# A change to a kernel

A Trainium2 kernel in Tile for eight cores. Each change is traced through the code before it is run; then its result is given, and at the end why.

## The inputs

From the reference program:

~~~python
kernel_name = 'mk_seq_preln_d1_jaxref_r4_24bb2b'
~~~

The reference program's inputs, by name, type and shape, before any split over the cores:

~~~text
L0_attn_x: bfloat16 [2, 2048, 256]
L0_attn_Wq: bfloat16 [256, 256]
L0_attn_Wk: bfloat16 [64, 256]
L0_attn_Wv: bfloat16 [64, 256]
L0_attn_Wg: bfloat16 [64, 256]
L0_attn_Wo: bfloat16 [256, 256]
L0_attn_q_gain: bfloat16 [16]
L0_attn_lambda_param: bfloat16 [16]
L0_ffn_gate_w: bfloat16 [16, 256]
L0_ffn_gate_b: bfloat16 [16]
L0_ffn_We1: bfloat16 [16, 256, 128]
L0_ffn_be1: bfloat16 [16, 128]
L0_ffn_We2: bfloat16 [16, 128, 256]
L0_ffn_be2: bfloat16 [16, 256]
L0_ffn_We3: bfloat16 [16, 256, 128]
L0_ffn_be3: bfloat16 [16, 128]
L0_ffn_ws1: bfloat16 [256, 256]
L0_ffn_bs1: bfloat16 [256]
L0_ffn_ws2: bfloat16 [256, 256]
L0_ffn_bs2: bfloat16 [256]
L0_ffn_ws3: bfloat16 [256, 256]
L0_ffn_bs3: bfloat16 [256]
~~~

## The kernel

This version passes the check below. Parts that the changes do not touch are left out, as marked.

~~~python
import math
import ml_dtypes
import numpy as np
import concourse.bass as bass
from concourse import mybir
from concourse.kernels.custom_comms.mesh import (
    tile_mesh_allgather_device,
    tile_mesh_alltoall_device,
)
F = mybir.dt.float32
B = mybir.dt.bfloat16
AF = mybir.ActivationFunctionType
ALU = mybir.AluOpType
AX = mybir.AxisListType
RG = [list(range(8))]
S = 2048
D = 256
NT = S // 128
NE = 16
EPS_F = 1.1920928955078125e-07
def input_shard_spec():
    heads = ("core_a", "core_b")
    return {
        "L0_attn_x": ("hbm", None, None),
        "L0_attn_Wq": (heads, None),
        "L0_attn_Wk": (heads, None),
        "L0_attn_Wv": (heads, None),
        "L0_attn_Wg": (heads, None),
        "L0_attn_q_gain": (heads,),
        "L0_attn_lambda_param": (heads,),
    }
def _tables():
    bf = ml_dtypes.bfloat16
    angles = (np.arange(0, 16, 2, dtype=np.float32) / np.float32(16)) * np.float32(math.pi)
# ... lines 35 to 40 left out
    ss = np.concatenate([sin, -sin], 1).reshape(NT, 128, 16).transpose(1, 0, 2)
    rot = np.stack([cc, ss], 2).astype(np.float32)
    k = np.arange(128)
    ident = np.eye(128, dtype=np.float32)
    cmask = np.where(k[:, None] <= k[None, :], np.float32(3e38), np.float32(0))
# ... lines 46 to 54 left out
    for p in range(128):
        q = p % 32
        km[p, 0] = 1.0 if (q < 8 or q == 16) else 0.0
        km[p, 1] = 1.0 if (8 <= q < 16 or q == 17) else 0.0
    return dict(sel=sel.astype(bf), rot=np.ascontiguousarray(rot), cst=cst, iblk=iblk.astype(bf), km=km)
def kernel(tc, ins, outs):
    nc = tc.nc
    out = outs[0]
    T = {k: nc.inline_tensor(v, name="tbl_" + k) for k, v in _tables().items()}
    x = ins["L0_attn_x"]
    I32 = mybir.dt.int32
    SC = 1.0 / math.sqrt(8.0)
    ISSUE = object()
    def rsqrt(pool, xin, shape, nm):
        y = pool.tile(shape, F, name=nm + "y")
        a = pool.tile(shape, F, name=nm + "a")
        nc.vector.tensor_scalar(a[:].bitcast(I32), xin[:].bitcast(I32), 1, None, op0=ALU.logical_shift_right)
        nc.vector.tensor_scalar(y[:].bitcast(I32), a[:].bitcast(I32), -1.0, float(0x5F3759DF), op0=ALU.mult, op1=ALU.add)
        for _ in range(2):
            nc.vector.tensor_tensor(a[:], y[:], y[:], op=ALU.mult)
            nc.vector.scalar_tensor_tensor(a[:], a[:], -0.5, xin[:], op0=ALU.mult, op1=ALU.mult)
            nc.vector.scalar_tensor_tensor(y[:], a[:], 1.5, y[:], op0=ALU.add, op1=ALU.mult)
        return y
    with (
        tc.sbuf_pool(name="const", bufs=1) as cp,
        tc.sbuf_pool(name="work", bufs=2) as wp,
        tc.sbuf_pool(name="ppool", bufs=12) as pp,
        tc.psum_pool(name="ps_s", bufs=3) as ps_s,
        tc.psum_pool(name="ps_m", bufs=1) as ps_m,
        tc.tile_pool(name="dram", bufs=1, space=bass.MemoryType.DRAM) as dp,
    ):
        pvbank = ps_m.tile([128, 512], F, name="pvbank")
        mbank = ps_m.tile([128, 512], F, name="mbank")
        turn = {"now": 0}
        def behind(inst, prev):
            if prev is not None:
                tc.add_manual_dep(
                    inst.ins,
                    prev.ins.name,
                    mybir.DependencyInfo(mybir.DependencyClass.NoSync, mybir.DependencyReason.DATA),
                    reason="issue order",
                )
        marks = {}
        def stile(name):
            return ps_s.tile([128, 1024], F, name=name, tag="s")
        class Part:
            def __init__(self, lo, count):
                self.lo, self.count = lo, count
            def f(self, a=0, b=None):
                hi = self.lo + (self.count if b is None else b)
                return mbank[:, 128 * (self.lo + a) : 128 * hi]
            def b(self, a=0, b=None):
                return self.f(a, b).bitcast(B)
        class Filler:
            def __init__(self, gen):
                self.gen, self.open, self.dead = gen, False, False
                self.go(None)
            def go(self, part):
                try:
                    v = self.gen.send(part)
                except StopIteration:
                    self.dead, self.open = True, False
                    return
                self.open = v is None
                if v is not None:
                    self.lo, self.hi, self.wait, self.rank = v
        wall = cp.tile([112, D], B, name="wall")
        xt = [cp.tile([128, 4, D], B, name=f"x{g}") for g in range(4)]
        nc.sync.dma_start(out=xt[0][:, 0:2, :], in_=x[0, 0:256, :].rearrange("(t p) d -> p t d", p=128))
        nc.scalar.dma_start(out=wall[64:80, :], in_=ins["L0_attn_Wk"][:, :])
        nc.sync.dma_start(out=wall[0:64, :], in_=ins["L0_attn_Wq"][:, :])
        nc.scalar.dma_start(out=wall[80:96, :], in_=ins["L0_attn_Wv"][:, :])
        nc.sync.dma_start(out=wall[96:112, :], in_=ins["L0_attn_Wg"][:, :])
        warm = cp.tile([1, 2], F, name="warm")
        nc.vector.memset(warm[:], 1.0)
        nc.scalar.activation(warm[:, 1:2], warm[:, 0:1], AF.Sqrt)
        cst = cp.tile([128, 256], B, name="cst")
        ident = cst[:, 0:128]
        cmask = cst[:, 128:256]
        nc.gpsimd.memset(ident, 0.0)
        nc.gpsimd.affine_select(out=ident, in_=ident, compare_op=ALU.not_equal, fill=1.0, base=0, pattern=[[-1, 128]], channel_multiplier=1)
        grow = cp.tile([1, 4], B, name="grow")
        nc.gpsimd.dma_start(out=grow[:], in_=ins["L0_attn_q_gain"][:].rearrange("(o h) -> o h", o=1))
        rot = cp.tile([128, NT, 2, 16], F, name="rot")
        nc.gpsimd.dma_start(out=rot[:], in_=T["rot"][:, :, :, :])
        nc.sync.dma_start(out=xt[0][:, 2:4, :], in_=x[0, 256:512, :].rearrange("(t p) d -> p t d", p=128))
        gl = cp.tile([128, 24], B, name="gl")
        nc.sync.dma_start(out=gl[:, 0:4], in_=ins["L0_attn_q_gain"][:].partition_broadcast(128))
        nc.sync.dma_start(out=gl[:, 4:8], in_=ins["L0_attn_lambda_param"][:].partition_broadcast(128))
        km = cp.tile([128, 2], F, name="km")
        nc.sync.dma_start(out=km[:], in_=T["km"][:, :])
        for g in range(1, 4):
            nc.sync.dma_start(out=xt[g][:], in_=x[0, 512 * g : 512 * g + 512, :].rearrange("(t p) d -> p t d", p=128))
        pid = nc.sync.partition_id()
        rof = (pid // 2) * 64
        ystage = []
        for g in range(4):
            t = cp.tile([128, 4, 128], B, name=f"yst{g}")
            nc.sync.dma_start(
                out=t[:, :, 64:128],
                in_=x[0, 512 * g : 512 * g + 512, bass.ds(rof, 64)].rearrange("(t p) d -> p t d", p=128),
            )
            ystage.append(t)
        we1 = cp.tile([128, 18, 2, 128], B, name="we1")
        we3 = cp.tile([128, 18, 2, 128], B, name="we3")
        we2 = cp.tile([128, 18, D], B, name="we2")
        lr1 = cp.tile([128, 18, 128], B, name="lr1")
        lr3 = cp.tile([128, 18, 128], B, name="lr3")
        won = cp.tile([128, 2, D], B, name="won")
        nc.sync.dma_start(out=won[:], in_=ins["L0_attn_Wo"][:, :].rearrange("(c n) k -> n c k", c=2))
        woi = cp.tile([128, 4, D], B, name="woi")
        nc.sync.dma_start(out=woi[64:128, :, :], in_=T["iblk"][:, :, :])
        gwn = cp.tile([16, D], B, name="gwn")
        nc.sync.dma_start(out=gwn[:], in_=ins["L0_ffn_gate_w"][:, :])
        for wt, lr, a, s in ((we1, lr1, "L0_ffn_We1", "L0_ffn_ws1"), (we3, lr3, "L0_ffn_We3", "L0_ffn_ws3")):
            for c in range(2):
                nc.sync.dma_start(out=wt[:, 0:16, c, :], in_=ins[a][:, 128 * c : 128 * c + 128, :].rearrange("e d i -> d e i"))
                nc.sync.dma_start(out=wt[:, 16:18, c, :], in_=ins[s][128 * c : 128 * c + 128, :].rearrange("d (e i) -> d e i", e=2))
            nc.sync.dma_start(out=lr[:, 0:16, :], in_=ins[a][:, 255, :].partition_broadcast(128))
            nc.sync.dma_start(out=lr[:, 16:18, :], in_=ins[s][255, :].rearrange("(e i) -> e i", e=2).partition_broadcast(128))
        nc.sync.dma_start(out=we2[:, 0:16, :], in_=ins["L0_ffn_We2"][:, :, :].rearrange("e i d -> i e d"))
        nc.sync.dma_start(out=we2[:, 16:18, :], in_=ins["L0_ffn_ws2"][:, :].rearrange("(e i) d -> i e d", e=2))
        sel = cp.tile([16, 16, 128], B, name="sel")
        nc.sync.dma_start(out=sel[:], in_=T["sel"][:, :, :])
        be2 = cp.tile([17, D], B, name="be2")
        nc.sync.dma_start(out=be2[0:16, :], in_=ins["L0_ffn_be2"][:, :])
        nc.sync.dma_start(out=be2[16:17, :], in_=ins["L0_ffn_bs2"][:].rearrange("(o d) -> o d", o=1))
        nc.sync.dma_start(out=gl[:, 8:24], in_=ins["L0_ffn_gate_b"][:].partition_broadcast(128))
        wT = cp.tile([128, 2, 112], B, name="wT")
        def proj_weights():
            pw = stile("pw")[:, 0:256].bitcast(B)
            for c in range(2):
                nc.tensor.transpose(pw[:, 128 * c : 128 * c + 112], wall[:, 128 * c : 128 * c + 128], ident[0:112, 0:112])
            nc.vector.tensor_copy(wT[:], pw[:, 0:256].rearrange("p (c o) -> p c o", c=2)[:, :, 0:112])
        gain5 = cp.tile([128, 5], F, name="gain5")
        nc.vector.memset(gain5[:], 1.0)
        nc.vector.tensor_copy(gain5[:, 0:4], gl[:, 0:4])
        lam8 = cp.tile([128, 8], F, name="lam8")
        nc.vector.memset(lam8[:], 1.0)
        nc.vector.tensor_copy(lam8[:, 4:8], gl[:, 4:8])
        QT, KA, KB, V = [], [], [], []
        qtoks, ktoks = [], []
        negmax = cp.tile([128, NT, 4, 2], B, name="negmax")
        nc.gpsimd.memset(negmax[:], 0.0)
        for g in range(4):
            qtok = cp.tile([128, 4, 128], B, name=f"qtok{g}")
            ktok = cp.tile([128, 4, 128], B, name=f"ktok{g}")
            vt = cp.tile([128, 4, 2, 9], B, name=f"v{g}")
            nc.gpsimd.memset(qtok[:], 0.0)
            nc.gpsimd.memset(ktok[:], 0.0)
            nc.gpsimd.memset(ktok[:].rearrange("p t (h r) -> p t h r", h=4)[:, :, :, 16:18], 1.0)
            nc.gpsimd.memset(vt[:, :, :, 8:9], 1.0)
            qtoks.append(qtok)
            ktoks.append(ktok)
            V.append(vt)
            if g == 0:
                nc.gpsimd.memset(cmask, 3e38)
                nc.gpsimd.affine_select(
                    out=cmask, in_=cmask, compare_op=ALU.is_ge, fill=0.0, base=0, pattern=[[1, 128]], channel_multiplier=-1
                )
            QT.append(cp.tile([128, 512], B, name=f"QT{g}"))
            KA.append(cp.tile([128, 512], B, name=f"KA{g}"))
            KB.append(cp.tile([128, 512], B, name=f"KB{g}"))
        def prologue(g, t0, nt, first, qk_only=None):
            xg = xt[g]
            qtok, ktok = qk_only or (qtoks[g], ktoks[g])
            nm = f"{g}_{t0}"
            xT = wp.tile([128, 2, 4, 128], B, name="xT")
            qk = wp.tile([128, 4, 112], F, name="qk")
            sq = wp.tile([128, 4, 80], F, name="sq")
            st = wp.tile([128, 4, 6], F, name="st")
            mv = wp.tile([128, 4, 2], F, name="mv")
            us = range(0, nt, 2)
            xc = wp.tile([128, 4, D], B, name="xc")
            for t in range(nt):
                bn = nc.vector.bn_stats(st[:, t, :], xg[:, t0 + t, :])
                if not first and not qk_only:
                    behind(bn, marks.get("kb"))
            for t in range(nt):
                nc.vector.bn_aggr(mv[:, t, :], st[:, t, :])
                nc.vector.tensor_scalar(xc[:, t, :], xg[:, t0 + t, :], mv[:, t, 0:1], None, op0=ALU.subtract)
            q = yield 2 * len(us), 2 * len(us), 0, 1
            pxs = []
            for u in us:
                px = stile(f"px{nm}")[:, 0:256].bitcast(B) if first else q.b(u, u + 2)
                for i in range(2):
                    for c in range(2):
                        o = (c * 2 + i) * 128
                        nc.tensor.transpose(px[:, o : o + 128], xc[:, u + i, 128 * c : 128 * c + 128], ident)
                pxs.append(px)
            yield None
            for u, px in zip(us, pxs):
                nc.vector.tensor_copy(xT[:, :, u : u + 2, :], px.rearrange("p (c t n) -> p c t n", c=2, t=2))
            q = yield 2 * len(us), 2 * len(us), 0, 1
            pqs = []
            for u in us:
                pq = stile(f"pq{nm}")[:, 0:256] if first else q.f(u, u + 2)
                pqv = pq[:, 0:224].rearrange("p (t o) -> p t o", t=2)
                for i in range(2):
                    for c in range(2):
                        nc.tensor.matmul(pqv[:, i, :], xT[:, c, u + i, :], wT[:, c, :], start=(c == 0), stop=(c == 1))
                pqs.append(pqv)
            yield None
            for u, pqv in zip(us, pqs):
                if first:
                    nc.scalar.activation(sq[:, u : u + 2, :], pqv[:, :, 0:80], AF.Square)
                    nc.scalar.copy(qk[:, u : u + 2, :], pqv)
                else:
                    nc.vector.tensor_copy(qk[:, u : u + 2, :], pqv)
            if not first:
                nc.gpsimd.tensor_tensor(sq[:, 0:nt, :], qk[:, 0:nt, 0:80], qk[:, 0:nt, 0:80], op=ALU.mult)
            qa = wp.tile([128, 4, 5, 16], F, name="qa")
            qb = wp.tile([128, 4, 5, 16], F, name="qb")
            qv = qk[:, 0:nt, 0:80].rearrange("p t (h r) -> p t h r", h=5)
            rt = rot[:, 4 * g + t0 : 4 * g + t0 + nt, :, :]
            cs = rt[:, :, 0, :].unsqueeze(2).broadcast_to([128, nt, 5, 16])
            sn = rt[:, :, 1, :].unsqueeze(2)
            vr = wp.tile([128, nt, 6], F, name=f"vr{nt}")
            ss = wp.tile([128, nt, 5], F, name=f"ss{nt}")
            nc.vector.tensor_scalar(vr[:, :, 5:6], mv[:, 0:nt, 1:2], 1e-5, None, op0=ALU.add)
            nc.vector.tensor_reduce(ss[:], sq[:, 0:nt, :].rearrange("p t (h r) -> p t h r", h=5), axis=AX.X, op=ALU.add)
            nc.vector.scalar_tensor_tensor(vr[:, :, 0:5], vr[:, :, 5:6].broadcast_to([128, nt, 5]), 16 * EPS_F, ss[:], op0=ALU.mult, op1=ALU.add)
            re = nc.vector if first and t0 == 0 else nc.gpsimd
            if first:
                sr = wp.tile([128, nt, 6], F, name=f"sr{nt}")
                nc.scalar.activation(sr[:], vr[:], AF.Sqrt)
            re.tensor_tensor(qa[:, 0:nt], qv, cs, op=ALU.mult)
            re.tensor_tensor(qb[:, 0:nt, :, 0:8], qv[:, :, :, 8:16], sn[:, :, :, 0:8].broadcast_to([128, nt, 5, 8]), op=ALU.mult)
            re.tensor_tensor(qb[:, 0:nt, :, 8:16], qv[:, :, :, 0:8], sn[:, :, :, 8:16].broadcast_to([128, nt, 5, 8]), op=ALU.mult)
            re.tensor_tensor(qa[:, 0:nt], qa[:, 0:nt], qb[:, 0:nt], op=ALU.add)
            if first:
                rr = wp.tile([128, nt, 6], F, name=f"rs{nt}")
                nc.vector.reciprocal(rr[:], sr[:])
            else:
                rr = rsqrt(wp, vr, [128, nt, 6], f"rr{nt}")
            rg = wp.tile([128, nt, 5], F, name=f"rg{nt}")
            nc.vector.scalar_tensor_tensor(rg[:], rr[:, :, 0:5], 4.0, gain5[:].unsqueeze(1).broadcast_to([128, nt, 5]), op0=ALU.mult, op1=ALU.mult)
            qd = qtok[:, t0 : t0 + nt, :].rearrange("p t (h r) -> p t h r", h=4)[:, :, :, 0:16]
            kd = ktok[:, t0 : t0 + nt, :].rearrange("p t (h r) -> p t h r", h=4)[:, :, :, 0:16]
            nc.vector.tensor_tensor(qd, qa[:, 0:nt, 0:4, :], rg[:, :, 0:4].unsqueeze(3).broadcast_to([128, nt, 4, 16]), op=ALU.mult)
            nc.vector.tensor_tensor(
                kd, qa[:, 0:nt, 4:5, :].broadcast_to([128, nt, 4, 16]), rg[:, :, 4:5].unsqueeze(3).broadcast_to([128, nt, 4, 16]), op=ALU.mult
            )
            if not qk_only:
                vg = wp.tile([128, nt, 32], F, name=f"vg{nt}")
                nc.vector.tensor_tensor(vg[:], qk[:, 0:nt, 80:112], rr[:, :, 5:6].broadcast_to([128, nt, 32]), op=ALU.mult)
            q = yield 2 * len(us), 2 * len(us), 0 if first else 2, 1
            pks = []
            for u in us:
                pk = stile(f"pk{nm}")[:, 0:256].bitcast(B) if first else q.b(u, u + 2)
                for i in range(2):
                    nc.tensor.transpose(pk[:, 128 * i : 128 * i + 128], qtok[:, t0 + u + i, :], ident)
                    nc.tensor.transpose(pk[:, 256 + 128 * i : 384 + 128 * i], ktok[:, t0 + u + i, :], ident)
                pks.append(pk)
            yield None
            for u, pk in zip(us, pks):
                o = 128 * (t0 + u)
                nc.vector.tensor_copy(QT[g][:, o : o + 256], pk[:, 0:256])
                nc.vector.tensor_scalar(KA[g][:, o : o + 256], pk[:, 256:512], km[:, 0:1], None, op0=ALU.mult)
                marks["kb"] = nc.vector.tensor_scalar(KB[g][:, o : o + 256], pk[:, 256:512], km[:, 1:2], None, op0=ALU.mult)
            if qk_only:
                return
            eg = wp.tile([128, nt, 16], F, name=f"eg{nt}")
            nc.scalar.activation(eg[:], vg[:, :, 16:32], AF.Tanh, scale=0.5)
            for c in range(2):
                nc.vector.scalar_tensor_tensor(
                    V[g][:, t0 : t0 + nt, c, 0:8], eg[:, :, 8 * c : 8 * c + 8], 1.0, vg[:, :, 8 * c : 8 * c + 8], op0=ALU.add, op1=ALU.mult
                )
        def row_maxima():
            mask = cp.tile([128, 128], F, name="rmask")
            nc.gpsimd.memset(mask[:], 3e38)
            nc.gpsimd.affine_select(
                out=mask[:], in_=mask[:], compare_op=ALU.is_ge, fill=-3e38, base=0, pattern=[[-1, 128]], channel_multiplier=1
            )
            toks = [cp.tile([128, 4, 128], B, name=f"rtok{i}") for i in range(2)]
            for tk in toks:
                nc.gpsimd.memset(tk[:], 0.0)
            proj_weights()
            for g in range(4):
                f = Filler(prologue(g, 0, 4, False, toks))
                while not f.dead:
                    f.go(None if f.open else Part(0, 4))
            for i in range(NT):
                g, nb = i // 4, i // 4 + 1
                pm = wp.tile([128, 8, 5], F, name="rpm")
                nc.vector.memset(pm[:], -3e38)
                for h in range(4):
                    for c in range(2):
                        for b in range(nb):
                            w = 512 if b < g else 128 * (i % 4 + 1)
                            ps = stile("rmx")
                            nc.tensor.matmul(
                                ps[:, 0:w],
                                QT[g][32 * h : 32 * h + 32, 128 * (i % 4) : 128 * (i % 4) + 128],
                                (KA, KB)[c][b][32 * h : 32 * h + 32, 0:w],
                                start=True,
                                stop=True,
                                tile_position=(32 * h, 0),
                            )
                            o = 2 * h + c
                            if b == g:
                                dg = wp.tile([128, 128], F, name="rdg")
                                nc.vector.tensor_tensor(dg[:], ps[:, w - 128 : w], mask[:], op=ALU.min)
                                nc.vector.tensor_reduce(pm[:, o, 4:5], dg[:], axis=AX.X, op=ALU.max)
                                w -= 128
                            if w:
                                nc.vector.tensor_reduce(pm[:, o, b : b + 1], ps[:, 0:w], axis=AX.X, op=ALU.max)
                nc.vector.tensor_reduce(negmax[:, i].rearrange("p h c -> p (h c)"), pm[:], axis=AX.X, op=ALU.max, negate=True)
        snds = {}
        def geom(ci, j):
            q0 = 256 * ci
            qlo = max(q0, 128 * j)
            return q0, qlo, q0 + 256 - qlo
        def qk_mm(ci, j):
            q0, qlo, w = geom(ci, j)
            g = q0 // 512
            kk = slice((j % 4) * 128, (j % 4) * 128 + 128)
            qs = slice(qlo - 512 * g, qlo - 512 * g + w)
            ss = [ps_s.tile([128, 2, 512], F, name=f"s_{ci}_{j}_{hp}", tag="s") for hp in range(2)]
            for c in range(2):
                K = (KA if c == 0 else KB)[j // 4]
                for h in (2, 3, 0, 1):
                    nc.tensor.matmul(
                        ss[h // 2][:, h % 2, c * w : c * w + w],
                        K[32 * h : 32 * h + 32, kk],
                        QT[g][32 * h : 32 * h + 32, qs],
                        start=True,
                        stop=True,
                        tile_position=(32 * h, 0),
                    )
            return ss
        def exp_mask(ci, j, hp, ss):
            q0, qlo, w = geom(ci, j)
            p = pp.tile([128, 2, 512], B, name=f"p_{ci}_{j}_{hp}", tag="p")
            nc.scalar.activation(p[:, :, 0 : 2 * w], ss[hp][:, :, 0 : 2 * w], AF.Exp, scale=SC)
            if 128 * j >= q0:
                pm = p[:, :, 0 : 2 * w].rearrange("p b (c w) -> p b c w", c=2)
                for b in range(2):
                    nc.vector.tensor_tensor(
                        pm[:, b, :, 0:128], pm[:, b, :, 0:128], cmask.unsqueeze(1).broadcast_to([128, 2, 128]), op=ALU.min
                    )
            return p
        def pv_mm(ci, j, ps, pvv):
            q0, qlo, w = geom(ci, j)
            for h in range(4):
# ... lines 400 to 412 left out
        def finish_chunk(ci, pvv):
            g, t0 = ci // 2, 2 * (ci % 2)
            rec = wp.tile([128, 2, 8, 1], F, name="rec")
            nc.vector.reciprocal(rec[:], pvv[:, :, :, 8:9])
            nc.vector.tensor_tensor(rec[:, :, :, 0], rec[:, :, :, 0], lam8[:].unsqueeze(1).broadcast_to([128, 2, 8]), op=ALU.mult)
            a = wp.tile([128, 2, 8, 8], F, name="a")
# ... lines 419 to 427 left out
            if ci < 6:
                if ci % 2 == 0:
                    snds[g] = cp.tile([128, 8, 64], B, name=f"snd{ci}")
# ... lines 431 to 435 left out
            else:
                sd = cp.tile([128, 8, 32], B, name=f"snd{ci}")
                nc.vector.tensor_copy(sd[:].rearrange("p s t -> p (s t)"), py[:, 0:256])
                f, hb = ci - 3, 32
            rcv = cp.tile([128, 8, hb], B, name=f"rcv{ci}")
            tile_mesh_alltoall_device(tc, rcv[:], sd[:], replica_groups=RG, stream="yx")
            rcvs[f] = rcv
        W = {}
        def weights():
            lg = cp.tile([16, 1], F, name="lg")
            behind(nc.vector.tensor_copy(lg[:], gwn[:, 255:256]), marks["kb"])
            gwc = cp.tile([16, D], B, name="gwc")
            nc.vector.tensor_scalar(gwc[:], gwn[:], lg[:], None, op0=ALU.subtract)
            gT = cp.tile([128, 2, 16], B, name="gT")
            W["gT"] = gT
            W["gb"] = cp.tile([128, 16], F, name="gb")
# ... lines 452 to 483 left out
        def ffn(f, last):
# ... lines 485 to 501 left out
            x2 = wp.tile([n, D], F, name=f"x2{n}")
            st = wp.tile([n, 6], F, name=f"st2{n}")
# ... lines 504 to 508 left out
            mv = wp.tile([n, 2], F, name=f"mv2{n}")
            nc.vector.bn_aggr(mv[:], st[:])
            ve = wp.tile([n, 1], F, name=f"ve2{n}")
            nc.vector.tensor_scalar(ve[:], mv[:, 1:2], 1e-5, None, op0=ALU.add)
            rs = rsqrt(wp, ve, [n, 1], f"rs{n}")
            xn = wp.tile([n, D], B, name=f"xn2{n}")
# ... lines 515 to 521 left out
            xT = wp.tile([128, 2, n], B, name=f"xT2{n}")
# ... lines 523 to 528 left out
            mx = wp.tile([n, 1], F, name=f"mx{n}")
            nc.vector.tensor_reduce(mx[:], pg[0:n, 0:16], axis=AX.X, op=ALU.max, negate=True)
            lg = pg[0:n, 0:16]
            if not last:
                lg = wp.tile([n, 16], F, name=f"lg{n}")
                nc.vector.tensor_copy(lg[:], pg[0:n, 0:16])
                lg = lg[:]
            hT = wp.tile([128, 18, n], B, name=f"hT{n}")
            cT = wp.tile([17, n], B, name=f"cT{n}")
            def gate():
                ex = wp.tile([n, 16], F, name=f"ex{n}")
                se = wp.tile([n, 1], F, name=f"se{n}")
                nc.scalar.activation(ex[:], lg, AF.Exp, bias=mx[:], accum_out=se[:])
                ri = wp.tile([n, 1], F, name=f"ri{n}")
                nc.vector.reciprocal(ri[:], se[:])
                og = wp.tile([n, 16], F, name=f"og{n}")
                sc = wp.tile([n, 16], F, name=f"sc{n}")
# ... lines 546 to 548 left out
                pm = wp.tile([n, 4, 2], F, name=f"pm{n}")
                nc.vector.tensor_reduce(pm[:], sv, axis=AX.X, op=ALU.max)
                gs = wp.tile([n, 4, 2], F, name=f"gs{n}")
                nc.vector.tensor_reduce(gs[:], sv, axis=AX.X, op=ALU.add)
                cr = wp.tile([n, 4, 1], F, name=f"cr{n}")
                nc.vector.tensor_tensor(cr[:], pm[:, :, 0:1], pm[:, :, 1:2], op=ALU.add)
                nc.vector.tensor_tensor(cr[:], cr[:], gs[:, :, 0:1], op=ALU.max)
                g8 = wp.tile([n, 8], F, name=f"g8{n}")
                nc.vector.memset(g8[:, 4:8], -1e30)
                nc.vector.tensor_tensor(g8[:, 0:4].unsqueeze(2), cr[:], gs[:, :, 1:2], op=ALU.max)
                t8 = wp.tile([n, 8], F, name=f"t8{n}")
                nc.vector.max(t8[:], g8[:])
                kp = wp.tile([n, 4], F, name=f"kp{n}")
                nc.vector.tensor_scalar(kp[:], g8[:, 0:4], t8[:, 1:2], -1e30, op0=ALU.is_lt, op1=ALU.mult)
                sm = wp.tile([n, 16], F, name=f"sm{n}")
# ... lines 564 to 569 left out
                s8 = wp.tile([n, 8], F, name=f"s8{n}")
                nc.vector.max(s8[:], sm[:])
                cb = wp.tile([n, 17], B, name=f"cb{n}")
                nc.vector.memset(cb[:, 16:17], 0.5)
                nc.vector.scalar_tensor_tensor(cb[:, 0:16], sm[:], s8[:, 1:2], og[:], op0=ALU.is_ge, op1=ALU.mult)
                return cb
            def up(e0, ne, ph):
                for a, wt in enumerate((we1, we3)):
                    for e in range(ne):
                        for c in range(2):
                            nc.tensor.matmul(ph[a][:, e * n : e * n + n], wt[:, e0 + e, c, :], xT[:, c, :], start=(c == 0), stop=(c == 1))
            def post(e0, ne, ph):
                w = ne * n
                he = wp.tile([128, 512], F, name="he")
                nc.scalar.activation(he[:, 0:w], ph[0], AF.Tanh, scale=0.5)
                hu = wp.tile([128, 512], B, name="hu")
                nc.vector.scalar_tensor_tensor(hu[:, 0:w], he[:, 0:w], 1.0, ph[0], op0=ALU.add, op1=ALU.mult)
                nc.vector.tensor_tensor(hT[:, e0 : e0 + ne, :].rearrange("p e t -> p (e t)"), hu[:, 0:w], ph[1], op=ALU.mult)
            def down(po, a, b):
                if a == 0:
                    nc.tensor.matmul(po[0:n, 0:D], cT[:], be2[:], start=True, stop=False)
                for e in range(a, b):
                    nc.tensor.matmul(po[0:n, 0:D], hT[:, e, :], we2[:, e, :], start=(e == a and a > 0), stop=(e == b - 1))
            if last:
                cb = gate()
                big = [ps_s.tile([128, 2, 512], F, name=f"sf_{e0}", tag="s") for e0 in range(2)]
# ... lines 596 to 600 left out
                for e0, ne, ph in batches:
                    w = ne * n
                    he = wp.tile([128, 512], F, name="he")
# ... lines 604 to 612 left out
                cbig = ps_s.tile([128, 16, n], F, name="cbig", tag="s")
# ... lines 614 to 620 left out
            else:
# ... lines 622 to 624 left out
                cbb = wp.tile([128, 16, n], B, name=f"cbb{n}")
# ... lines 626 to 630 left out
                t_gate = turn["now"]
                def comb(lo, hi):
                    for e in range(lo, hi, 2):
                        h = hT[:, e : e + 2, :].rearrange("p e t -> p (e t)")
                        eng = nc.gpsimd if n == 128 else nc.vector
                        eng.tensor_tensor(h, h, cbb[:, e : e + 2, :].rearrange("p e t -> p (e t)"), op=ALU.mult)
# ... lines 637 to 639 left out
                while True:
                    now = turn["now"]
                    if t_comb is None and now >= t_gate + 3:
# ... lines 643 to 647 left out
                        cd = dp.tile([16, n], B, name=f"cd{nm}")
                        nc.sync.dma_start(out=cd[:], in_=cT[0:16, :])
                        nc.sync.dma_start(out=cbb[:], in_=cd[:].partition_broadcast(128))
                        t_comb = turn["now"] + 2
                    elif done >= parts[0][1]:
# ... lines 653 to 657 left out
                        if b == 18:
                            break
                        nc.vector.tensor_tensor(x2[:], po[0:n, 0:D], x2[:], op=ALU.add)
                    elif e0 < 18:
                        q = yield 2, 4, 0, 4
                        ne = min(q.count // 2 * k, 18 - e0)
                        h = q.count // 2
                        ph = [q.f(0, h)[:, 0 : ne * n], q.f(h, 2 * h)[:, 0 : ne * n]]
# ... lines 666 to 668 left out
                        e0 += ne
                    else:
                        yield 0, 0, 0, 4
                        yield None
                    if t_comb is not None and turn["now"] >= t_comb and done < e0:
                        hi = e0 if e0 == 18 else e0 // 2 * 2
                        comb(done, min(hi, 16))
                        done = hi
            ot = cp.tile([n, D], B, name=f"ot{nm}")
            nc.vector.tensor_tensor(ot[:], po[0:n, 0:D], x2[:], op=ALU.add)
            al = cp.tile([n, 8, D], B, name=f"al{nm}")
            tile_mesh_allgather_device(tc, al[:], ot[:], "R p f -> S p R f", replica_groups=RG, stream="out")
            for b in range(2):
                nc.sync.dma_start(
                    out=out[b, q0 : q0 + C, :].rearrange("(r t) d -> t r d", r=8),
                    in_=al[hb * b : hb * b + hb, :, :],
                )
        units = [(ci, j) for ci in range(8) for j in range(2 * ci + 2)]
        pvs = {}
        def do_pv(u):
            ci, j, ps = u
            if ci not in pvs:
                pv = pvbank[:, 256 * (ci % 2) : 256 * (ci % 2) + 256]
                nc.vector.memset(pv[:, 0:144], 0.0)
                pvs[ci] = pv[:, 0:144].rearrange("p (q h v) -> p q h v", q=2, h=8)
            pv_mm(ci, j, ps, pvs[ci])
            if j == 2 * ci + 1:
                return finish_chunk(ci, pvs[ci])
        active = []
        def close_parts():
            turn["now"] += 1
            for f in active:
                if f.open:
                    f.go(None)
            active[:] = [f for f in active if not f.dead]
        def open_parts():
            used = 0
            for f in sorted(active, key=lambda f: f.rank):
                if f.wait > 0:
                    f.wait -= 1
                elif f.lo <= 4 - used:
                    n = min(f.hi, 4 - used)
                    n = 2 if n == 3 else n
                    part = Part(used, n)
                    used += n
                    f.go(part)
            active[:] = [f for f in active if not f.dead]
        def run_all():
            while active:
                close_parts()
                open_parts()
        gsq = cp.tile([1, 5], F, name="gsq")
        gflag = cp.tile([1, 1], I32, name="gflag")
        nc.vector.tensor_tensor(gsq[:, 0:4], grow[:], grow[:], op=ALU.mult)
        nc.vector.tensor_reduce(gsq[:, 4:5], gsq[:, 0:4], axis=AX.X, op=ALU.max)
        nc.vector.tensor_scalar(gflag[:], gsq[:, 4:5], 100.0, None, op0=ALU.is_gt)
        big_gain = nc.values_load(
            gflag[0:1, 0:1], engines=[mybir.EngineType.PE, mybir.EngineType.DVE, mybir.EngineType.Pool], min_val=0, max_val=1
        )
        with tc.If(big_gain != 0):
            row_maxima()
        for g in range(4):
            nc.gpsimd.tensor_copy(qtoks[g][:].rearrange("p t (h r) -> p t h r", h=4)[:, :, :, 16:18], negmax[:, 4 * g : 4 * g + 4])
        plan = {
            3: [weights],
            9: [lambda: ffn(0, False), lambda: prologue(2, 0, 4, False)],
            23: [lambda: ffn(1, False)],
            30: [lambda: prologue(3, 0, 4, False)],
            45: [lambda: ffn(2, False)],
            59: [lambda: ffn(3, False)],
        }
        with tc.manual_schedule(engines={mybir.EngineType.PE, mybir.EngineType.Activation}):
            active += [Filler(prologue(0, 0, 2, True)), Filler(prologue(0, 2, 2, True))]
            open_parts()
            proj_weights()
            run_all()
            pend = None
            s_next = qk_mm(*units[0])
            active.append(Filler(prologue(1, 0, 4, False)))
            open_parts()
            for ui, (ci, j) in enumerate(units):
                cur = s_next
                p0 = exp_mask(ci, j, 0, cur)
                close_parts()
                if ui + 1 < len(units):
                    s_next = qk_mm(*units[ui + 1])
                if pend is not None:
                    fin = do_pv(pend)
                    if fin is not None:
                        active.append(Filler(fin))
                for fac in plan.get(ui, []):
                    active.append(Filler(fac()))
                open_parts()
                p1 = exp_mask(ci, j, 1, cur)
                pend = (ci, j, [p0, p1])
            active.append(Filler(do_pv(pend)))
            run_all()
            active.append(Filler(ffn(4, True)))
            run_all()
~~~

## The check

Each version is built for the chip and then run in the instruction-level simulator with its race detector on. The run must end, and the outputs must be finite and agree with the reference within bounds. A version can fail by a data race, a semaphore race, a deadlock, NaN or inf, wrong values, a read of memory that it has not written, or a refusal by the build. The simulator fills memory that was never written with NaN and refuses most reads of bytes that still belong to an earlier tile. Tile gives a tile its slot at its first write; tiles of one tag take their slots in the order in which the code first writes them, while other ready work may be reordered; a deadlock over slots is found when the kernel is built.

## Change 1, to the kernel above

~~~diff
--- before.py
+++ after.py
@@ -78,7 +78,7 @@
     with (
         tc.sbuf_pool(name="const", bufs=1) as cp,
         tc.sbuf_pool(name="work", bufs=2) as wp,
-        tc.sbuf_pool(name="ppool", bufs=12) as pp,
+        tc.sbuf_pool(name="ppool", bufs=10) as pp,
         tc.psum_pool(name="ps_s", bufs=3) as ps_s,
         tc.psum_pool(name="ps_m", bufs=1) as ps_m,
         tc.tile_pool(name="dram", bufs=1, space=bass.MemoryType.DRAM) as dp,
@@ -121,6 +121,8 @@
         wall = cp.tile([112, D], B, name="wall")
         xt = [cp.tile([128, 4, D], B, name=f"x{g}") for g in range(4)]
         nc.sync.dma_start(out=xt[0][:, 0:2, :], in_=x[0, 0:256, :].rearrange("(t p) d -> p t d", p=128))
+        gl = cp.tile([128, 24], B, name="gl")
+        nc.scalar.dma_start(out=gl[:, 0:4], in_=ins["L0_attn_q_gain"][:].partition_broadcast(128))
         nc.scalar.dma_start(out=wall[64:80, :], in_=ins["L0_attn_Wk"][:, :])
         nc.sync.dma_start(out=wall[0:64, :], in_=ins["L0_attn_Wq"][:, :])
         nc.scalar.dma_start(out=wall[80:96, :], in_=ins["L0_attn_Wv"][:, :])
@@ -133,13 +135,11 @@
         cmask = cst[:, 128:256]
         nc.gpsimd.memset(ident, 0.0)
         nc.gpsimd.affine_select(out=ident, in_=ident, compare_op=ALU.not_equal, fill=1.0, base=0, pattern=[[-1, 128]], channel_multiplier=1)
-        grow = cp.tile([1, 4], B, name="grow")
-        nc.gpsimd.dma_start(out=grow[:], in_=ins["L0_attn_q_gain"][:].rearrange("(o h) -> o h", o=1))
+        nc.gpsimd.memset(cmask, 3e38)
+        nc.gpsimd.affine_select(out=cmask, in_=cmask, compare_op=ALU.is_ge, fill=0.0, base=0, pattern=[[1, 128]], channel_multiplier=-1)
         rot = cp.tile([128, NT, 2, 16], F, name="rot")
         nc.gpsimd.dma_start(out=rot[:], in_=T["rot"][:, :, :, :])
         nc.sync.dma_start(out=xt[0][:, 2:4, :], in_=x[0, 256:512, :].rearrange("(t p) d -> p t d", p=128))
-        gl = cp.tile([128, 24], B, name="gl")
-        nc.sync.dma_start(out=gl[:, 0:4], in_=ins["L0_attn_q_gain"][:].partition_broadcast(128))
         nc.sync.dma_start(out=gl[:, 4:8], in_=ins["L0_attn_lambda_param"][:].partition_broadcast(128))
         km = cp.tile([128, 2], F, name="km")
         nc.sync.dma_start(out=km[:], in_=T["km"][:, :])
@@ -197,38 +197,36 @@
         negmax = cp.tile([128, NT, 4, 2], B, name="negmax")
         nc.gpsimd.memset(negmax[:], 0.0)
         for g in range(4):
-            qtok = cp.tile([128, 4, 128], B, name=f"qtok{g}")
-            ktok = cp.tile([128, 4, 128], B, name=f"ktok{g}")
-            vt = cp.tile([128, 4, 2, 9], B, name=f"v{g}")
-            nc.gpsimd.memset(qtok[:], 0.0)
-            nc.gpsimd.memset(ktok[:], 0.0)
-            nc.gpsimd.memset(ktok[:].rearrange("p t (h r) -> p t h r", h=4)[:, :, :, 16:18], 1.0)
-            nc.gpsimd.memset(vt[:, :, :, 8:9], 1.0)
-            qtoks.append(qtok)
-            ktoks.append(ktok)
-            V.append(vt)
-            if g == 0:
-                nc.gpsimd.memset(cmask, 3e38)
-                nc.gpsimd.affine_select(
-                    out=cmask, in_=cmask, compare_op=ALU.is_ge, fill=0.0, base=0, pattern=[[1, 128]], channel_multiplier=-1
-                )
+            qtoks.append(cp.tile([128, 4, 128], B, name=f"qtok{g}"))
+            ktoks.append(cp.tile([128, 4, 128], B, name=f"ktok{g}"))
+            V.append(cp.tile([128, 4, 2, 9], B, name=f"v{g}"))
             QT.append(cp.tile([128, 512], B, name=f"QT{g}"))
             KA.append(cp.tile([128, 512], B, name=f"KA{g}"))
             KB.append(cp.tile([128, 512], B, name=f"KB{g}"))
-        def prologue(g, t0, nt, first, qk_only=None):
+        def clear_tokens():
+            for g in range(4):
+                qtok, ktok, vt = qtoks[g], ktoks[g], V[g]
+                nc.gpsimd.memset(qtok[:], 0.0)
+                nc.gpsimd.memset(ktok[:], 0.0)
+                nc.gpsimd.memset(ktok[:].rearrange("p t (h r) -> p t h r", h=4)[:, :, :, 16:18], 1.0)
+                nc.gpsimd.tensor_copy(qtok[:].rearrange("p t (h r) -> p t h r", h=4)[:, :, :, 16:18], negmax[:, 4 * g : 4 * g + 4])
+                nc.gpsimd.memset(vt[:, :, :, 8:9], 1.0)
+        def prologue(g, t0, nt, first, qk_only=None, act=False):
             xg = xt[g]
+            tp = cp if first else wp
             qtok, ktok = qk_only or (qtoks[g], ktoks[g])
             nm = f"{g}_{t0}"
-            xT = wp.tile([128, 2, 4, 128], B, name="xT")
-            qk = wp.tile([128, 4, 112], F, name="qk")
-            sq = wp.tile([128, 4, 80], F, name="sq")
-            st = wp.tile([128, 4, 6], F, name="st")
-            mv = wp.tile([128, 4, 2], F, name="mv")
+            fs = "_f" if first else ""
+            xT = tp.tile([128, 2, 4, 128], B, name=f"xT{fs}")
+            qk = tp.tile([128, 4, 112], F, name=f"qk{fs}")
+            sq = tp.tile([128, 4, 80], F, name=f"sq{fs}")
+            st = tp.tile([128, 4, 6], F, name=f"st{fs}")
+            mv = tp.tile([128, 4, 2], F, name=f"mv{fs}")
             us = range(0, nt, 2)
-            xc = wp.tile([128, 4, D], B, name="xc")
+            xc = tp.tile([128, 4, D], B, name=f"xc{fs}")
             for t in range(nt):
                 bn = nc.vector.bn_stats(st[:, t, :], xg[:, t0 + t, :])
-                if not first and not qk_only:
+                if not first and not qk_only and not act:
                     behind(bn, marks.get("kb"))
             for t in range(nt):
                 nc.vector.bn_aggr(mv[:, t, :], st[:, t, :])
@@ -256,38 +254,38 @@
                 pqs.append(pqv)
             yield None
             for u, pqv in zip(us, pqs):
-                if first:
+                if act:
                     nc.scalar.activation(sq[:, u : u + 2, :], pqv[:, :, 0:80], AF.Square)
                     nc.scalar.copy(qk[:, u : u + 2, :], pqv)
                 else:
                     nc.vector.tensor_copy(qk[:, u : u + 2, :], pqv)
-            if not first:
-                nc.gpsimd.tensor_tensor(sq[:, 0:nt, :], qk[:, 0:nt, 0:80], qk[:, 0:nt, 0:80], op=ALU.mult)
-            qa = wp.tile([128, 4, 5, 16], F, name="qa")
-            qb = wp.tile([128, 4, 5, 16], F, name="qb")
+            if not act:
+                (nc.vector if qk_only else nc.gpsimd).tensor_tensor(sq[:, 0:nt, :], qk[:, 0:nt, 0:80], qk[:, 0:nt, 0:80], op=ALU.mult)
+            qa = tp.tile([128, 4, 5, 16], F, name=f"qa{fs}")
+            qb = tp.tile([128, 4, 5, 16], F, name=f"qb{fs}")
             qv = qk[:, 0:nt, 0:80].rearrange("p t (h r) -> p t h r", h=5)
             rt = rot[:, 4 * g + t0 : 4 * g + t0 + nt, :, :]
             cs = rt[:, :, 0, :].unsqueeze(2).broadcast_to([128, nt, 5, 16])
             sn = rt[:, :, 1, :].unsqueeze(2)
-            vr = wp.tile([128, nt, 6], F, name=f"vr{nt}")
-            ss = wp.tile([128, nt, 5], F, name=f"ss{nt}")
+            vr = tp.tile([128, nt, 6], F, name=f"vr{nt}{fs}")
+            ss = tp.tile([128, nt, 5], F, name=f"ss{nt}{fs}")
             nc.vector.tensor_scalar(vr[:, :, 5:6], mv[:, 0:nt, 1:2], 1e-5, None, op0=ALU.add)
             nc.vector.tensor_reduce(ss[:], sq[:, 0:nt, :].rearrange("p t (h r) -> p t h r", h=5), axis=AX.X, op=ALU.add)
             nc.vector.scalar_tensor_tensor(vr[:, :, 0:5], vr[:, :, 5:6].broadcast_to([128, nt, 5]), 16 * EPS_F, ss[:], op0=ALU.mult, op1=ALU.add)
-            re = nc.vector if first and t0 == 0 else nc.gpsimd
+            re = nc.vector if first or qk_only else nc.gpsimd
             if first:
-                sr = wp.tile([128, nt, 6], F, name=f"sr{nt}")
+                sr = tp.tile([128, nt, 6], F, name=f"sr{nt}{fs}")
                 nc.scalar.activation(sr[:], vr[:], AF.Sqrt)
             re.tensor_tensor(qa[:, 0:nt], qv, cs, op=ALU.mult)
             re.tensor_tensor(qb[:, 0:nt, :, 0:8], qv[:, :, :, 8:16], sn[:, :, :, 0:8].broadcast_to([128, nt, 5, 8]), op=ALU.mult)
             re.tensor_tensor(qb[:, 0:nt, :, 8:16], qv[:, :, :, 0:8], sn[:, :, :, 8:16].broadcast_to([128, nt, 5, 8]), op=ALU.mult)
             re.tensor_tensor(qa[:, 0:nt], qa[:, 0:nt], qb[:, 0:nt], op=ALU.add)
             if first:
-                rr = wp.tile([128, nt, 6], F, name=f"rs{nt}")
+                rr = tp.tile([128, nt, 6], F, name=f"rs{nt}{fs}")
                 nc.vector.reciprocal(rr[:], sr[:])
             else:
-                rr = rsqrt(wp, vr, [128, nt, 6], f"rr{nt}")
-            rg = wp.tile([128, nt, 5], F, name=f"rg{nt}")
+                rr = rsqrt(tp, vr, [128, nt, 6], f"rr{nt}")
+            rg = tp.tile([128, nt, 5], F, name=f"rg{nt}{fs}")
             nc.vector.scalar_tensor_tensor(rg[:], rr[:, :, 0:5], 4.0, gain5[:].unsqueeze(1).broadcast_to([128, nt, 5]), op0=ALU.mult, op1=ALU.mult)
             qd = qtok[:, t0 : t0 + nt, :].rearrange("p t (h r) -> p t h r", h=4)[:, :, :, 0:16]
             kd = ktok[:, t0 : t0 + nt, :].rearrange("p t (h r) -> p t h r", h=4)[:, :, :, 0:16]
@@ -296,9 +294,9 @@
                 kd, qa[:, 0:nt, 4:5, :].broadcast_to([128, nt, 4, 16]), rg[:, :, 4:5].unsqueeze(3).broadcast_to([128, nt, 4, 16]), op=ALU.mult
             )
             if not qk_only:
-                vg = wp.tile([128, nt, 32], F, name=f"vg{nt}")
+                vg = tp.tile([128, nt, 32], F, name=f"vg{nt}{fs}")
                 nc.vector.tensor_tensor(vg[:], qk[:, 0:nt, 80:112], rr[:, :, 5:6].broadcast_to([128, nt, 32]), op=ALU.mult)
-            q = yield 2 * len(us), 2 * len(us), 0 if first else 2, 1
+            q = yield 2 * len(us), 2 * len(us), 0 if act else 2, 1
             pks = []
             for u in us:
                 pk = stile(f"pk{nm}")[:, 0:256].bitcast(B) if first else q.b(u, u + 2)
@@ -314,7 +312,7 @@
                 marks["kb"] = nc.vector.tensor_scalar(KB[g][:, o : o + 256], pk[:, 256:512], km[:, 1:2], None, op0=ALU.mult)
             if qk_only:
                 return
-            eg = wp.tile([128, nt, 16], F, name=f"eg{nt}")
+            eg = tp.tile([128, nt, 16], F, name=f"eg{nt}{fs}")
             nc.scalar.activation(eg[:], vg[:, :, 16:32], AF.Tanh, scale=0.5)
             for c in range(2):
                 nc.vector.scalar_tensor_tensor(
@@ -322,13 +320,13 @@
                 )
         def row_maxima():
             mask = cp.tile([128, 128], F, name="rmask")
-            nc.gpsimd.memset(mask[:], 3e38)
-            nc.gpsimd.affine_select(
-                out=mask[:], in_=mask[:], compare_op=ALU.is_ge, fill=-3e38, base=0, pattern=[[-1, 128]], channel_multiplier=1
-            )
-            toks = [cp.tile([128, 4, 128], B, name=f"rtok{i}") for i in range(2)]
+            pt = stile("rmt")[:, 0:64].bitcast(B)
+            nc.tensor.transpose(pt, cmask, ident)
+            nc.vector.tensor_scalar(mask[:], pt, 1.0, 2e38, op0=ALU.min, op1=ALU.mult)
+            nc.vector.tensor_scalar(mask[:], mask[:], -1e38, None, op0=ALU.add)
+            toks = (qtoks[3], ktoks[3])
             for tk in toks:
-                nc.gpsimd.memset(tk[:], 0.0)
+                nc.vector.memset(tk[:], 0.0)
             proj_weights()
             for g in range(4):
                 f = Filler(prologue(g, 0, 4, False, toks))
@@ -674,9 +672,9 @@
                         hi = e0 if e0 == 18 else e0 // 2 * 2
                         comb(done, min(hi, 16))
                         done = hi
-            ot = cp.tile([n, D], B, name=f"ot{nm}")
+            ot = wp.tile([n, D], B, name=f"ot{n}")
             nc.vector.tensor_tensor(ot[:], po[0:n, 0:D], x2[:], op=ALU.add)
-            al = cp.tile([n, 8, D], B, name=f"al{nm}")
+            al = wp.tile([n, 8, D], B, name=f"al{n}")
             tile_mesh_allgather_device(tc, al[:], ot[:], "R p f -> S p R f", replica_groups=RG, stream="out")
             for b in range(2):
                 nc.sync.dma_start(
@@ -717,19 +715,8 @@
             while active:
                 close_parts()
                 open_parts()
-        gsq = cp.tile([1, 5], F, name="gsq")
-        gflag = cp.tile([1, 1], I32, name="gflag")
-        nc.vector.tensor_tensor(gsq[:, 0:4], grow[:], grow[:], op=ALU.mult)
-        nc.vector.tensor_reduce(gsq[:, 4:5], gsq[:, 0:4], axis=AX.X, op=ALU.max)
-        nc.vector.tensor_scalar(gflag[:], gsq[:, 4:5], 100.0, None, op0=ALU.is_gt)
-        big_gain = nc.values_load(
-            gflag[0:1, 0:1], engines=[mybir.EngineType.PE, mybir.EngineType.DVE, mybir.EngineType.Pool], min_val=0, max_val=1
-        )
-        with tc.If(big_gain != 0):
-            row_maxima()
-        for g in range(4):
-            nc.gpsimd.tensor_copy(qtoks[g][:].rearrange("p t (h r) -> p t h r", h=4)[:, :, :, 16:18], negmax[:, 4 * g : 4 * g + 4])
         plan = {
+            1: [lambda: prologue(1, 0, 4, False)],
             3: [weights],
             9: [lambda: ffn(0, False), lambda: prologue(2, 0, 4, False)],
             23: [lambda: ffn(1, False)],
@@ -737,15 +724,34 @@
             45: [lambda: ffn(2, False)],
             59: [lambda: ffn(3, False)],
         }
+        pa = Filler(prologue(0, 0, 2, True, act=True))
+        gsq = cp.tile([1, 5], F, name="gsq")
+        gflag = cp.tile([1, 1], I32, name="gflag")
+        nc.vector.tensor_tensor(gsq[:, 0:4], gl[0:1, 0:4], gl[0:1, 0:4], op=ALU.mult)
+        nc.vector.tensor_reduce(gsq[:, 4:5], gsq[:, 0:4], axis=AX.X, op=ALU.max)
+        nc.vector.tensor_scalar(gflag[:], gsq[:, 4:5], 100.0, None, op0=ALU.is_gt)
+        big_gain = nc.values_load(
+            gflag[0:1, 0:1], engines=[mybir.EngineType.PE, mybir.EngineType.DVE], min_val=0, max_val=1
+        )
+        with tc.If(big_gain != 0, preferred_fallthrough_block=False):
+            row_maxima()
+        clear_tokens()
         with tc.manual_schedule(engines={mybir.EngineType.PE, mybir.EngineType.Activation}):
-            active += [Filler(prologue(0, 0, 2, True)), Filler(prologue(0, 2, 2, True))]
-            open_parts()
+            pa.go(Part(0, 2))
             proj_weights()
-            run_all()
+            pa.go(None)
+            pa.go(Part(0, 2))
+            pa.go(None)
+            pb = Filler(prologue(0, 2, 2, False, act=True))
+            pb.go(Part(0, 2))
+            pa.go(Part(0, 2))
+            pb.go(None)
+            pb.go(Part(2, 2))
+            pa.go(None)
             pend = None
             s_next = qk_mm(*units[0])
-            active.append(Filler(prologue(1, 0, 4, False)))
-            open_parts()
+            pb.go(None)
+            active.append(pb)
             for ui, (ci, j) in enumerate(units):
                 cur = s_next
                 p0 = exp_mask(ci, j, 0, cur)
~~~

### Trace

1. The hunks in order:
 - `ppool`: 12 to 10 slots of tag "p".
 - `gl` is allocated earlier, and its columns 0:4 load on the scalar queue. `grow` and its DMA go.
 - `cmask` is built right after `ident`, on Pool.
 - The token memsets move into `clear_tokens()`, which also takes the negmax copy.
 - `prologue` gains `act`. With `first`, its tiles come from `cp` under "_f" names. The engine choices for `sq`, `re` and the third yield's wait depend on `act` or `qk_only`.
 - `row_maxima`: the mask comes from a PE transpose of `cmask`, and toks are `qtoks[3], ktoks[3]`, cleared on Vector.
 - `ot` and `al` move from `cp` to `wp`, named by n.
 - The flag block moves after `pa`. The If covers PE and DVE only.
 - `plan` gains `1: [prologue(1)]`, and the pre-loop start of `prologue(1)` goes.
 - The pre-loop schedule is driven by hand through `pa` and `pb`.

2. ppool. Each unit writes two "p" tiles, and `pend` holds the pair until `do_pv` at the next trip. At most about four are needed live in program order, against 10 slots. Closed.

3. `gl`. Columns 0:4, 4:8 and 8:24 are written by separate DMAs on disjoint bytes. `gain5` and `gsq` read 0:4 after that DMA in program order, and no printed line still uses `grow`. Closed.

4. Does any instruction inside the If run on an engine outside `[PE, DVE]`? With `qk_only` set, `sq` uses `nc.vector`, `re` is `nc.vector`, `first` and `act` are False (no Square, copy or Sqrt), and `return` comes before the Tanh. `proj_weights` uses PE and DVE. The mask uses `nc.tensor.transpose` and two vector ops. None is on Pool or ScalarE. Closed.

5. Is the new mask right? `cmask[k,q]` is 3e38 for k <= q, else 0. Transposed, row q holds 3e38 for k <= q. `min 1.0, mult 2e38` gives 2e38 or 0, and adding -1e38 gives +1e38 or -1e38. As a `min` operand this still masks. `pt` is bf16, 128 columns of unit step with an even count, so by the Trainium skill's PSUM page each transposed element lands at its own address, and VectorE may read bf16 from PSUM. Closed.

6. Tokens. `row_maxima` uses `qtoks[3]` and `ktoks[3]` as scratch. Afterwards `clear_tokens()` zeroes all the tokens, sets the ones columns of `ktok` and copies `negmax`. `pa` before the If only reaches its first yield, so it has written only `st_f`, `mv_f` and `xc_f`, in `cp`, away from the branch's `wp` tiles. Its `qd` and `kd` writes come after `clear_tokens()`. Closed.

7. The hand-driven prologues. `pa.go(Part)` gives px, `go(None)` the xT copy, `go(Part)` pq, `go(None)` the evacuation, `go(Part)` pk, and `go(None)` QT[0], KA[0], KB[0] columns 0:256 and V[0] tiles 0:2. `wT` is written by `proj_weights()` before pq reads it. `pb` takes px from mbank columns 0:256 and pq from 256:512. The pq matmul's start clears flag bits over the bank, but the transposes in the other half are not accumulated onto, so nothing is lost. `qk_mm(0,0)` reads QT[0] columns 0:256 and KA[0]/KB[0] 0:128, all written by `pa`. Closed.

8. `pb` in the loop. Its third yield has wait `0 if act`, so at ui=0 `open_parts` gives it Part(0,2). At ui=1 `close_parts` runs its tail, writing QT[0] 256:512. Next comes `qk_mm(units[2]) = (1,0)`, with q0=256, which reads QT[0] 256:512. The write precedes the read in the text. Closed.

9. Is `prologue(1)` done before its first reader? Units: ci=0 has ui 0-1, ci=1 has ui 2-5, ci=2 starts at ui 6. `geom(2, 0)` has q0=512, so `g = q0 // 512` is 1 and `qk_mm` reads `QT[1]`. That call is `s_next = qk_mm(*units[ui + 1])` at ui=5, after ui=5's `close_parts()`.

10. The new timeline, in the best case with parts always free:
 - ui=1: `plan` creates the Filler (lo=hi=4); `open_parts` sends Part(0,4), px transposes.
 - ui=2: `close_parts` copies xT; `open_parts` sends the pq part.
 - ui=3: `close_parts` runs to the third yield. `act` is False, so its wait is 2; `open_parts` makes it 1.
 - ui=4: `open_parts` makes it 0.
 - ui=5: `close_parts` does nothing for it, as `open` is False; `qk_mm(2,0)` is traced here; then `open_parts` sends the pk part.
 - ui=6: `close_parts` writes QT[1], KA[1], KB[1] and V[1].
 Other fillers (finish_chunk, partly left out, and weights) can only delay this.

11. Is that a miscount? The same count on the old code: the first part opens before the loop, the second at ui=0, the third yield comes at ui=1, wait goes to 1 at ui=1 and 0 at ui=2, pk opens at ui=3, QT[1] is written in `close_parts` of ui=4, and `qk_mm(2,0)` is at ui=5. By this best-case count the old order held with one trip to spare. The change shifts it two trips, so the miss is real.

12. Does anything else write QT[1] before? Only `row_maxima`, under `tc.If(big_gain != 0)`. That text gives the tile a traced writer and so a slot, so the build need not object. At run time the branch is skipped unless some squared gain exceeds 100. With ordinary gains QT[1] is still untouched, and Tile orders the later copy after the early matmul as a write after a read, so the order cannot repair itself. It is not a race, and no cycle forms.

13. What follows: QT[1] lies in `cp` with its own name, so no earlier tile owned those bytes; they hold the NaN fill. The matmul for (2,0) puts NaN into the scores. `exp_mask(2,0,…)` applies Exp with no mask, since 128*0 >= 512 is false, so p is NaN; pv adds it to chunk 2's sums, and the output would be NaN.

14. The remaining places. `prologue(2)` starts at ui=9, writes at ui=14 in the best case, and is first read at ui=19. `prologue(3)` starts at ui=30, writes at ui=35 in the best case, and is read at ui=41. `al` and `ot` in `wp` have two slots per n, released by the output DMAs. The `cp` additions are roughly 10 KiB, against 4 KiB from `ppool`, 2 KiB from the old rtok tiles and more from `al`; the total cannot be formed from the printed lines.

15. Weighing. One fault is certain on every schedule when the branch is skipped: QT[1] is read at ui=5 before its only executed write at ui=6. The bytes never belonged to another tile, so the read yields the NaN fill rather than a refusal for ownership; NaN turning up is the likeliest report, an unwritten-read report the alternative. The forecast is a failure by NaN.

Verdict before the run: it produces NaN or inf (chance of passing: 4 in 100).

### Result

The version read memory that it had not written, or went out of bounds.

~~~text
concourse.bass_interp.WorkerFailure: Worker process crashed during simulation: 1 (exit code 1), 2 (exit code 1), 3 (exit code 1), 4 (exit code 1), 5 (exit code 1), 6 (exit code 1), 7 (exit code 1), 8 (exit code 1)
Worker 1 raised RuntimeError: Attempt to read data for sbuf tensor QT1_203 (id: 43) accessed memory that's uninitialized
(The other workers' errors are in this exception's `raised`, and on stderr.)
~~~

## Trying a fix

Steps 9 to 11 found it: the uninitialized `QT1_203` is `QT[1]`, read by `qk_mm(2, 0)` at ui=5 and written at ui=6. The repair must write it by ui=5; `plan[0]` would not, because `pb` holds two parts then and `prologue(1)` needs four.

~~~diff
--- before.py
+++ after.py
@@ -297,5 +297,5 @@
                 vg = tp.tile([128, nt, 32], F, name=f"vg{nt}{fs}")
                 nc.vector.tensor_tensor(vg[:], qk[:, 0:nt, 80:112], rr[:, :, 5:6].broadcast_to([128, nt, 32]), op=ALU.mult)
-            q = yield 2 * len(us), 2 * len(us), 0 if act else 2, 1
+            q = yield 2 * len(us), 2 * len(us), 0 if act else 1 if g == 1 else 2, 1
             pks = []
             for u in us:
@@ -717,5 +717,4 @@
                 open_parts()
         plan = {
-            1: [lambda: prologue(1, 0, 4, False)],
             3: [weights],
             9: [lambda: ffn(0, False), lambda: prologue(2, 0, 4, False)],
@@ -752,5 +751,7 @@
             s_next = qk_mm(*units[0])
             pb.go(None)
-            active.append(pb)
+            pc = Filler(prologue(1, 0, 4, False))
+            pc.go(Part(0, 4))
+            active += [pb, pc]
             for ui, (ci, j) in enumerate(units):
                 cur = s_next
~~~

The first transposes now precede the loop. At ui=0 `pb` takes two parts; `pq` opens at ui=1, and the wait of 1 makes `pk` eligible at ui=3, exactly as in the passing kernel. `QT[1]` is then written by ui=5, before its reader. From ui=2 the competition for parts is unchanged. The remaining risk is a fault hidden until now, chiefly three `al` tiles of one size sharing two slots under a collective. Chance of passing: 77 in 100.

The patched version passed the check.

The pass confirms that `QT[1]` is now written before (2,0) reads it; it was not run on a chip. The patch cures the order, giving up the trip-1 start in `plan` and one trip of wait. By the best-case count, either the early px or the wait of 1 alone would do, at trip 5. The forecast's "three `al` tiles of one size" is likely only, because it rests on left-out lines.

## Why change 1 failed

Tile keeps dependent accesses in the order in which the code writes them, so a score matmul must be written after the copy that fills its `QT`. That order comes from the hand-driven trips: the copy stands in `close_parts`, ahead of the same trip's `qk_mm`. Before the change, px opened ahead of the loop, which put the copy at trip 4 in the best case. A chip would be harmed too: by the code, the matmul would multiply leftover SBUF contents.

The trace in hindsight. The cause was right, but the predicted symptom was not: the trace ranked NaN above the report that came. Steps 9 to 11 decided it; recounted in the best case, trips 6, 4 and 5 hold, and so do the later margins in step 14 (14 before 19, 35 before 41).

Step 13, "the output would be NaN", and step 15, "NaN turning up is the likeliest report", are false: the simulator stopped at the read of uninitialized memory, so that matmul formed no score. Step 15 did list that report as the alternative. Step 14 is also wrong on one point: the printed output DMAs read only `al`, while `ot` is read by `tile_mesh_allgather_device`, so they do not release it.

In step 10 the left-out parts of `finish_chunk` and `weights` could only add delay, so the miss did not rest on them. The pass of the patched version shows that any delay there stays within its one spare trip. It also settles step 14's open space total: the added tiles fit. No second fault showed.

To carry over. When a staged producer is started later in a hand-driven schedule, count the trip of the last write to the bytes that a read needs, waits included, against the first trip that traces that read, and note whether the write stands before or after the read within the trip.
